# A change to a kernel

A Trainium2 kernel in Tile. Each change is traced through the code before it is run; then its result is given, and at the end why.

## The inputs

From the reference program:

~~~python
kernel_name = 'mk_conv_preact_d4_conv_nchw192_7a8d68'
~~~

The reference program's inputs, by name, type and shape:

~~~text
x: float32 [16, 192, 32, 32]
L0_conv_ln_w: float32 [192]
L0_conv_ln_b: float32 [192]
L0_conv_w_up: float32 [192, 768]
L0_conv_b_up: float32 [768]
L0_conv_conv_k: float32 [384, 4]
L0_conv_conv_b: float32 [384]
L0_conv_w_q: float32 [384, 384]
L0_conv_w_k: float32 [384, 384]
L0_conv_w_i: float32 [1152, 12]
L0_conv_b_i: float32 [12]
L0_conv_w_f: float32 [1152, 12]
L0_conv_b_f: float32 [12]
L0_conv_skip: float32 [384]
L0_conv_mh_w: float32 [384]
L0_conv_mh_b: float32 [384]
L0_conv_w_down: float32 [384, 192]
L0_conv_b_down: float32 [192]
L0_conv_w_lin: float32 [192, 192]
L0_conv_b_lin: float32 [192]
L0_conv_conv2_w: float32 [192, 192, 3, 3]
L0_conv_conv2_b: float32 [192]
L0_conv_bn_g: float32 [192]
L0_conv_bn_b: float32 [192]
L1_conv_preproj_w: float32 [6, 32]
L1_conv_preproj_b: float32 [6]
L1_conv_enc_w: float32 [2, 6, 3]
L1_conv_q_w: float32 [2, 6, 3]
L1_conv_k_w: float32 [2, 6, 3]
L1_conv_q_proj_w: float32 [4, 6]
L1_conv_q_proj_b: float32 [4]
L1_conv_k_proj_w: float32 [4, 6]
L1_conv_k_proj_b: float32 [4]
L1_conv_ln_gamma: float32 [4]
L1_conv_ln_beta: float32 [4]
L1_conv_raw_tau: float32 []
L1_conv_attn_gate: float32 []
L2_conv_w_off: float32 [18, 192, 3, 3]
L2_conv_b_off: float32 [18]
L2_conv_w_def: float32 [192, 1, 3, 3]
L3_conv_w_in: float32 [510, 192, 1, 1]
L3_conv_w_dw: float32 [1020, 1, 3, 3]
L3_conv_fft_w: float32 [510, 1, 1, 2, 2]
L3_conv_w_out: float32 [192, 510, 1, 1]
~~~

## The kernel

This version passes the check below. Parts that the changes do not touch are left out, as marked.

~~~python
import math
from contextlib import ExitStack
from types import SimpleNamespace
import numpy as np
import concourse.bass as bass
import concourse.tile as tile
from concourse import mybir
F32 = mybir.dt.float32
I32 = mybir.dt.int32
AF = mybir.ActivationFunctionType
ALU = mybir.AluOpType
AX = mybir.AxisListType
PSUM = bass.MemoryType.PSUM
ACT = {mybir.EngineType.Activation}
DRAM = bass.MemoryType.DRAM
HW = 1024
HS = 512
def groupstats(nc, pool, mm, cn, x):
    st = pool.tile([96, 2, 2, 6], F32, tag="gnst", name="gnst")
    mv = pool.tile([96, 2, 2], F32, tag="gnmv", name="gnmv")
    for k in range(2):
        for h in range(2):
# ... lines 23 to 28 left out
    gm = pool.tile([96, 2], F32, tag="gngm", name="gngm")
    nc.vector.tensor_copy(gm, pg[:96, 0:2])
    dd = pool.tile([96, 2], F32, tag="gndd", name="gndd")
# ... lines 32 to 38 left out
    rs = pool.tile([96, 2], F32, tag="gnrs", name="gnrs")
    nc.scalar.activation(rs, pv[:96, 0:2], AF.Ln, bias=cn.eps5[:96])
    nc.scalar.activation(rs, rs, AF.Exp, scale=-0.5)
    return gm, rs
def groupnorm(nc, pool, mm, cn, x, out):
    gm, rs = yield from groupstats(nc, pool, mm, cn, x)
    nm = pool.tile([96, 2], F32, tag="gnnm", name="gnnm")
    nc.vector.scalar_tensor_tensor(nm, gm, -1.0, rs, ALU.mult, ALU.mult)
    yield 1.5
    for k in range(2):
        xk = x[k] if len(out[k].shape) == 2 else x[k].rearrange("p (r w) -> p r w", w=32)
        nc.scalar.activation(out[k], xk, AF.Identity, bias=nm[:, k:k + 1], scale=rs[:, k:k + 1])
# ... lines 51 to 53 left out
def const_cols(nc, pool, cn, vals):
    t = pool.tile([128, len(vals)], F32, name="constcols")
    for j, (name, v) in enumerate(vals):
        nc.vector.memset(t[:, j:j + 1], v)
        setattr(cn, name, t[:, j:j + 1])
def load(nc, pool, ap, name, eng=None):
    t = pool.tile(list(ap.shape), F32, name=name)
    (eng or nc.sync).dma_start(t, ap)
    return t
def weave(streams):
    streams = [[s[2] if len(s) > 2 else 0.0, s[1], s[0]] for s in streams]
    while streams:
        s = min(streams, key=lambda s: s[0])
        try:
            s[0] += next(s[2]) / s[1]
        except StopIteration:
            streams.remove(s)
def phase_a(tc, d, ydram, stats, cn, nb):
    nc = tc.nc
    with ExitStack() as ctx:
        wp = ctx.enter_context(tc.tile_pool(name="a_w", bufs=1))
        pp = ctx.enter_context(tc.tile_pool(name="a_ps", bufs=3, space=PSUM))
        def mm(name="mm"):
            return pp.tile([128, 512], F32, tag="mm", name=name, bufs=3)
        se = pp.tile([128, 2, 2, 256], F32, tag="se", name="se", bufs=1)
        def ch(name="ch"):
            return pp.tile([128, 512], F32, tag="ch", name=name, bufs=3)
        dp = ctx.enter_context(tc.tile_pool(name="a_d", bufs=1, space=DRAM))
        gd = dp.tile([2 * nb, 4, 12, 128], F32, name="gd")
        sctx = ctx.enter_context(ExitStack())
        sp = sctx.enter_context(tc.tile_pool(name="a_s", bufs=1))
# ... lines 85 to 87 left out
        wq = wp.tile([128, 3, 384], F32, name="wq")
        nc.sync.dma_start(wq, d["w_q"].rearrange("(k p) n -> p k n", p=128))
        wk = wp.tile([128, 3, 384], F32, name="wk")
        nc.sync.dma_start(wk, d["w_k"].rearrange("(k p) n -> p k n", p=128))
        wqk = sp.tile([128, 6, 44], F32, name="wqk")
        nc.sync.dma_start(wqk, d["w_if"][0:768].rearrange("(k p) n -> p k n", p=128))
        wif = wp.tile([128, 3, 44], F32, name="wif")
        nc.sync.dma_start(wif, d["w_if"][768:1152].rearrange("(k p) n -> p k n", p=128))
        bif = load(nc, wp, d["b_if"], "bif")
        wdown = wp.tile([128, 3, 256], F32, name="wdown")
        nc.sync.dma_start(wdown, d["w_down"].rearrange("(k p) n -> p k n", p=128))
        wlin = load(nc, wp, d["w_lin"], "wlin")
        wc2 = wp.tile([128, 5, 4, 192], F32, name="wc2")
# ... lines 101 to 106 left out
        ones1 = wp.tile([12, 128], F32, name="ones1")
        nc.vector.memset(ones1, 1.0)
        ones2 = wp.tile([128, 2, 128], F32, name="ones2")
        nc.vector.memset(ones2[:, 0, :], 1.0 / 192.0)
        nc.vector.memset(ones2[:, 1, :], 1.0 / 384.0)
        def c192(n):
            return v192[:, :, V192[n]]
        def c128(n, j):
            o = V128[n] + j
            return v128[:, o:o + 1]
        bup = wp.tile([128, 6], F32, name="bup")
# ... lines 118 to 123 left out
        wup2 = wp.tile([128, 2, 768], F32, name="wup2")
        for k in range(2):
            nc.vector.tensor_scalar_mul(wup2[:, k, :], wup[:, k, :], c192("ln_w")[:, k:k + 1])
        wqT = sp.tile([128, 3, 384], F32, name="wqT")
        nc.sync.dma_start(wqT, d["w_qT"].rearrange("(k p) n -> p k n", p=128))
        wkT = sp.tile([128, 3, 384], F32, name="wkT")
        nc.sync.dma_start(wkT, d["w_kT"].rearrange("(k p) n -> p k n", p=128))
        wg = wp.tile([128, 3, 44], F32, name="wg")
# ... lines 132 to 145 left out
        p1 = ctx.enter_context(tc.tile_pool(name="a_1", bufs=1))
        p2 = ctx.enter_context(tc.tile_pool(name="a_2", bufs=2))
        def t512(name):
            return p2.tile([128, HS], F32, tag="t512", name=name, bufs=4)
        v33_ = []
        for i in range(2):
            t = p1.tile([128, 12, 33], F32, name=f"v33{i}")
            nc.vector.memset(t[:, :, 32:33], 1.0)
            v33_.append(t)
        w12 = p1.tile([76, 512], F32, name="w12")
        nc.vector.memset(w12, 0.0)
        qbd = p1.tile([128, 3, 2, 128], F32, name="qbd")
        nc.gpsimd.memset(qbd, 0.0)
        yraw_ = [p1.tile([128, 2, 16, 34], F32, name=f"yraw{i}") for i in range(2)]
        for t in yraw_:
            nc.gpsimd.memset(t, 0.0)
        yt = p1.tile([128, 4, 2, 34, 16], F32, name="yt")
        nc.gpsimd.memset(yt, 0.0)
        bn0 = p1.tile([128, nb, 2, 6], F32, name="bn0")
        bn1 = p1.tile([128, nb, 6], F32, name="bn1")
        cst = p1.tile([128, 3, 132], F32, name="cst")
        SC = 32.0 ** -0.5
        tables = "natural_log_exp_and_others"
        nc.scalar.preload_act_table_set(tables)
        def silu(*aps):
            with tc.manual_schedule(engines=ACT):
                nc.scalar.preload_act_table_set("silu_and_others")
                for ap in aps:
                    nc.scalar.activation(ap, ap, AF.Silu)
                nc.scalar.preload_act_table_set(tables)
        xs = [None] * nb
        prev = SimpleNamespace(xin=None, mc=None)
        def norm192(x):
            st = p2.tile([128, 2, 2, 6], F32, tag="gnst", name="gnst")
            mv = p2.tile([128, 2, 2], F32, tag="gnmv", name="gnmv")
# ... lines 181 to 184 left out
            def groups(name, v):
                p = mm(name)
                for k in range(2):
                    for j, r in ((0, 128), (1, 64)):
                        nc.tensor.matmul(p[:, k:k + 1], g192[:r, j, k, :], v[:r, j:j + 1],
                                         start=(j == 0), stop=(j == 1))
                return p[:, 0:2]
            gm = p2.tile([128, 2], F32, tag="gngm", name="gngm")
            nc.vector.tensor_copy(gm, groups("pgn", mv[:, :, 0]))
            dd = p2.tile([128, 2], F32, tag="gndd", name="gndd")
# ... lines 195 to 197 left out
            rs = p2.tile([128, 2], F32, tag="gnrs", name="gnrs")
# ... lines 199 to 203 left out
        def both(name, w, c0, x):
            p = [mm(name) for _ in range(2)]
            for i in range(2):
                nc.tensor.matmul(p[i], w[:, 0, c0 + i * 128:c0 + (i + 1) * 128], x[:, 0, :], start=True, stop=False)
            for i in range(2):
                r = slice(i * 64, i * 64 + 64)
                nc.tensor.matmul(p[i], w[r, 1, c0 + i * 128:c0 + (i + 1) * 128], x[r, 1, :], start=False, stop=True)
            return p
        def one(name, w, c0, x):
            p = mm(name)
            for k, r in ((0, 128), (1, 64)):
                nc.tensor.matmul(p, w[:r, k, c0:c0 + 128], x[:r, k, :], start=(k == 0), stop=(k == 1))
            return p
        def front(n, o):
            b, hf = n // 2, n % 2
            if hf == 0:
                x = p1.tile([128, 2, HW], F32, tag="x", name="x")
# ... lines 221 to 231 left out
            hn = p2.tile([128, 2, HS], F32, tag="hn", name="hn")
# ... lines 233 to 243 left out
            xin = p2.tile([128, 3, 3 + HS], F32, tag="xin", name="xin")
# ... lines 245 to 249 left out
            xa = p2.tile([128, 3, HS], F32, tag="xa", name="xa")
# ... lines 251 to 262 left out
            lin = p2.tile([128, 2, HS], F32, tag="lin", name="lin")
# ... lines 264 to 272 left out
            gt = p1.tile([44, HS], F32, tag="gt", name="gt")
# ... lines 274 to 276 left out
            gi = p1.tile([12, HS], F32, tag="gi", name="gi")
            nc.vector.tensor_copy(gi, gt[32:44, :])
            gf = gt[0:12, :]
            lf = p1.tile([12, HS], F32, tag="lf", name="lf")
# ... lines 281 to 284 left out
            m_ = p1.tile([12, 1 + HS], F32, tag="m", name="m")
# ... lines 286 to 290 left out
            mc = p2.tile([12, 1], F32, tag="mc", name="mc")
# ... lines 292 to 303 left out
            wt = p1.tile([12, 4, 128], F32, tag="lf", name="wt")
# ... lines 305 to 308 left out
            mch = p1.tile([12, 4], F32, tag="mch", name="mch")
            nc.vector.tensor_copy(mch, w1t[:, :, 0])
            nc.vector.tensor_tensor(w1t, gch, mch.unsqueeze(2).to_broadcast([12, 4, 128]), ALU.add)
            fc = p1.tile([12, 4], F32, tag="fc", name="fc")
# ... lines 313 to 315 left out
            qT = p2.tile([128, 3, HS], F32, tag="qT", name="qT")
            kT = p2.tile([128, 3, HS], F32, tag="kT", name="kT")
            for ct in range(3):
# ... lines 319 to 330 left out
                if ct == 1:
# ... lines 332 to 334 left out
                    wtm = p2.tile([128, 4, 76], F32, tag="wtm", name="wtm")
# ... lines 336 to 340 left out
                    fcb = p2.tile([128, 3, 4], F32, tag="fcb", name="fcb")
# ... lines 342 to 347 left out
        def quotients(c, num, ho):
            cs = slice(c * 128, (c + 1) * 128)
            den = p2.tile([128, 12], F32, tag="den", name="den")
# ... lines 351 to 353 left out
            mu = p2.tile([128, 12], F32, tag="mu", name="mu")
            nc.vector.tensor_reduce(mu, num[:, :, 0:32], AX.X, ALU.add)
            nc.vector.tensor_scalar_mul(mu, mu, 1.0 / 32.0)
            hc = p2.tile([128, 12, 32], F32, tag="hc", name="hc")
# ... lines 358 to 362 left out
            vr = p2.tile([128, 12], F32, tag="vr", name="vr")
# ... lines 364 to 401 left out
        def chunks(n, o):
# ... lines 403 to 406 left out
            for c in range(4):
                cs = slice(c * 128, (c + 1) * 128)
                v33 = v33_[c % 2]
                dm = p2.tile([128, 12, 128], F32, tag="dm", name="dm")
# ... lines 411 to 421 left out
                kw = p1.tile([128, 12, 32], F32, tag="kw", name="kw")
# ... lines 423 to 431 left out
                num = p2.tile([128, 12, 33], F32, tag="num", name="num")
# ... lines 433 to 437 left out
                if not (hf == 1 and c == 3):
# ... lines 439 to 444 left out
                    dc = p1.tile([128, 3, 132], F32, tag="dc", name="dc")
# ... lines 446 to 451 left out
                for ct in range(3):
# ... lines 453 to 459 left out
                    pt = p2.tile([128, 512], F32, tag="pt", name="pt")
# ... lines 461 to 472 left out
                if c == 1:
                    sz = p1.tile([128, 3, HS], F32, tag="sz", name="sz")
# ... lines 475 to 527 left out
        def fronts():
            for n in range(2 * nb):
                yield from front(n, os_[n])
        def recurrences():
            for n in range(2 * nb):
                yield from chunks(n, os_[n])
            yield 3.0
            yield from late.todo
        def convolutions():
            for b in range(nb):
                yield from conv(b)
        weave([(fronts(), 43.6), (recurrences(), 48.5, 1.02), (convolutions(), 14.5, 3.25)])
        nc.sync.dma_start(stats[0:128], bn0)
        for hf in range(2):
            nc.sync.dma_start(stats[128:192, :, hf, :], bn1[hf * 64:hf * 64 + 64])
RV = {"preproj_b": (0, 6), "gamma": (6, 4), "beta": (10, 4), "raw_tau": (14, 1), "gate": (15, 1), "ang": (16, 108)}
def angle_sin(nc, pool, out, v, n, name):
    vi = pool.tile([64, n], I32, name=name + "_i")
    vf = pool.tile([64, n], F32, name=name + "_f")
    nc.vector.tensor_copy(vi, v)
    nc.vector.tensor_copy(vf, vi)
    r = pool.tile([64, n], F32, name=name + "_r")
# ... lines 550 to 557 left out
def circuits(tc, d, cn):
    nc = tc.nc
    with tc.tile_pool(name="q_1", bufs=1) as p1, tc.tile_pool(name="q_2", bufs=4) as p2:
        ang = p1.tile([64, 108], F32, name="ang")
        o, n = RV["ang"]
        nc.sync.dma_start(ang, d["rowvec"][0:1, o:o + n].partition_broadcast(64).rearrange("q o n -> q (o n)"))
        s = p1.tile([64, 108], F32, name="q_s")
        c = p1.tile([64, 108], F32, name="q_c")
        v = p1.tile([64, 108], F32, name="q_v")
        nc.vector.tensor_scalar_mul(v, ang, 0.25 / math.pi)
        angle_sin(nc, p1, s, v, 108, "qs")
        v2 = p1.tile([64, 108], F32, name="q_v2")
# ... lines 570 to 575 left out
        def prod(a, b_, name):
            t = p1.tile([64, 36], F32, name=name)
            nc.vector.tensor_mul(t, a, b_)
            return t
# ... lines 580 to 595 left out
        nq = p1.tile([64, 36], F32, name="q_nq")
        nc.vector.tensor_scalar_mul(nq, gq, -1.0)
        nr = p1.tile([64, 36], F32, name="q_nr")
        nc.vector.tensor_scalar_mul(nr, gr, -1.0)
        def fresh(tag="st"):
            return p2.tile([64, 3, 64], F32, tag=tag, name="qst")
        def gate(st, i, g):
            hi, lo = 1 << i, 32 >> i
            sc_ = slice(g, g + 1)
            def half(x, b_, comp):
                w = x.rearrange("p c (h b l) -> p (c h) b l", h=hi, b=2)
                return w[:, comp * hi:(comp + 2) * hi, b_, :]
            new = fresh()
            tmp = p2.tile([64, 2, 64], F32, tag="tmp", name="qtmp")
# ... lines 610 to 625 left out
                def part(x, c_, t_):
                    return x.rearrange("p k (h c t l) -> p (k h) c t l", h=1 << i, c=2, t=2)[:, :, c_, t_, :]
                def keep(x):
                    return x.rearrange("p k (h c m) -> p (k h) c m", h=1 << i, c=2)[:, :, 0, :]
            else:
                def part(x, c_, t_):
                    return x.rearrange("p k (t m c) -> p k t m c", t=2, c=2)[:, :, t_, :, c_]
                def keep(x):
                    return x.rearrange("p k (m c) -> p (k m) c", c=2)[:, :, 0]
# ... lines 635 to 638 left out
        def pqc(st, which):
            for dpt in range(2):
                for i in range(6):
                    st = gate(st, i, which * 12 + dpt * 6 + i)
                for i in range(6):
                    st = cnot(st, i, (i + 1) % 6)
            return st
        st = fresh()
        nc.vector.memset(st, 0.0)
        nc.vector.tensor_copy(st[:, 1, :], cn.ident[0:64, 0:64])
        enc = pqc(st, 0)
        ekeep = p1.tile([64, 3, 64], F32, name="q_enc")
# ... lines 651 to 655 left out
def phase_b(tc, d, out, ydram, stats, cn, nb):
    nc = tc.nc
    with ExitStack() as ctx:
        wp = ctx.enter_context(tc.tile_pool(name="b_w", bufs=1))
        p1 = ctx.enter_context(tc.tile_pool(name="b_1", bufs=1))
        p2 = ctx.enter_context(tc.tile_pool(name="b_2", bufs=2))
        dp = ctx.enter_context(tc.tile_pool(name="b_d", bufs=1, space=DRAM))
        pp = ctx.enter_context(tc.tile_pool(name="b_ps", bufs=2, space=PSUM))
        def big(name):
            return pp.tile([128, 1024], F32, tag="big", name=name, bufs=2)
        def mm(name):
            return pp.tile([128, 512], F32, tag="mm", name=name, bufs=2)
        def ps(tag):
            return pp.tile([128, 512], F32, tag=tag, name=tag, bufs=1)
        def sb(tag, bufs, n=HW):
            return lambda name: p2.tile([128, n], F32, tag=tag, name=name, bufs=bufs)
        v4, e4, u4 = sb("v4", 5), sb("e4", 3), sb("u4", 3)
        u8 = sb("u8", 2, 2048)
        psit, xp, u384 = sb("psit", 2, HS), sb("xp", 3, HS), sb("u384", 2, 384)
        def pairs(name):
            return p2.tile([128, 2, 192], F32, tag="acc", name=name, bufs=5)
        def xtile(name):
            return p2.tile([96, 2, HW], F32, tag="x", name=name, bufs=2)
        v96 = load(nc, wp, d["v96"], "v96b")
        preproj = load(nc, wp, d["preproj"], "preproj")
        rv = wp.tile([128, 16], F32, name="rv")
        nc.sync.dma_start(rv, d["rowvec"][0:1, 0:16].partition_broadcast(128).rearrange("q o n -> q (o n)"))
        def row(n):
            o, m = RV[n]
            return rv[:, o:o + m]
        zsgn = load(nc, wp, d["zsgn"], "zsgn")
        projT = load(nc, wp, d["projT"], "projT")
        woff = wp.tile([96, 2, 9, 32], F32, name="woff")
        nc.sync.dma_start(woff, d["w_off"].rearrange("(k p) t n -> p k t n", p=96))
        wdef = wp.tile([128, 9, 192], F32, name="wdef")
        nc.sync.dma_start(wdef.rearrange("p t c -> p (t c)"),
                          d["w_def"].partition_broadcast(128).rearrange("q o n -> q (o n)"))
        gridb = wp.tile([128, 8, 18], F32, name="gridb")
        nc.sync.dma_start(gridb.rearrange("p t c -> p (t c)"), d["grid"])
        boff = wp.tile([128, 18], F32, name="boff")
        nc.sync.dma_start(boff, d["b_off"].partition_broadcast(128).rearrange("q n o -> q (n o)"))
        nc.vector.tensor_tensor(gridb, gridb, boff.unsqueeze(1).to_broadcast([128, 8, 18]), ALU.add)
        wdw = wp.tile([128, 24, 4], F32, name="wdw")
# ... lines 699 to 704 left out
        wout = wp.tile([128, 2, 2, 192], F32, name="wout")
        nc.sync.dma_start(wout, d["w_out"])
        win = wp.tile([96, 2, 512], F32, name="win")
        nc.sync.dma_start(win, d["w_in"].rearrange("(k p) a n -> p k (a n)", p=96))
        fft = wp.tile([128, 4, 2, 2], F32, name="fft")
# ... lines 710 to 712 left out
        for w in range(2):
            nc.tensor.matmul(pa[:, w * 4:w * 4 + 4], zsgn, projT[:, w, :], start=True, stop=True)
        amat = wp.tile([128, 2, 52], F32, name="amat")
        nc.vector.memset(amat, 0.0)
        nc.vector.tensor_copy(amat[:, :, 20:24], pa[:, 0:8].rearrange("p (a b) -> p a b", a=2))
        projb = load(nc, wp, d["projb"], "projb")
        tw = wp.tile([128, 8], F32, name="tauw")
        raw = row("raw_tau")
        nc.vector.scalar_tensor_tensor(tw[:, 0:1], raw, -1.0, raw, ALU.mult, ALU.min)
        nc.scalar.activation(tw[:, 1:2], tw[:, 0:1], AF.Exp)
        nc.vector.tensor_scalar_add(tw[:, 2:3], tw[:, 1:2], 1.0)
        nc.scalar.activation(tw[:, 3:4], tw[:, 2:3], AF.Ln)
        nc.vector.tensor_scalar(tw[:, 4:5], tw[:, 2:3], -1.0, 1e-30, ALU.add, ALU.max)
        nc.vector.reciprocal(tw[:, 4:5], tw[:, 4:5])
        nc.vector.tensor_mul(tw[:, 3:4], tw[:, 3:4], tw[:, 4:5])
        nc.vector.tensor_scalar(tw[:, 5:6], tw[:, 2:3], 1.0, None, ALU.is_equal)
        nc.vector.tensor_add(tw[:, 3:4], tw[:, 3:4], tw[:, 5:6])
        nc.vector.tensor_mul(tw[:, 3:4], tw[:, 3:4], tw[:, 1:2])
        nc.vector.tensor_scalar_max(tw[:, 6:7], raw, 0.0)
        nc.vector.tensor_add(tw[:, 3:4], tw[:, 3:4], tw[:, 6:7])
        rtau = wp.tile([128, 2], F32, name="rtau")
# ... lines 734 to 738 left out
        bn = wp.tile([96, 2, 2], F32, name="bnmv")
        bsc = wp.tile([96, 2], F32, name="bnsc")
        bsh = wp.tile([96, 2], F32, name="bnsh")
        for k in range(2):
            nc.vector.bn_aggr(bn[:, k, :], bnst[:, k, :, :, :].rearrange("p b h s -> p (b h s)"))
        nc.scalar.activation(bsc, bn[:, :, 1], AF.Ln, bias=cn.eps5[:96])
        nc.scalar.activation(bsc, bsc, AF.Exp, scale=-0.5)
        nc.vector.tensor_mul(bsc, bsc, v96[:, :, V96["bn_g"]])
        nc.vector.tensor_mul(bsh, bn[:, :, 0], bsc)
        nc.vector.tensor_sub(bsh, v96[:, :, V96["bn_b"]], bsh)
        xpad = p1.tile([96, 2, 34, 34], F32, name="xpad")
        nc.gpsimd.memset(xpad, 0.0)
        pad = p1.tile([128, 2, 4, 34 * 16], F32, name="pad")
        nc.gpsimd.memset(pad, 0.0)
        vo = [p1.tile([128, 8, 96], F32, name=f"vo{i}") for i in range(3)]
        for t in vo:
            nc.vector.memset(t[:, :, 32:64], 1.0)
        qp, kp = (p1.tile([128, 8, 70], F32, name=name) for name in ("qp", "kp"))
        kt_, qt_ = ([p1.tile([128, HW], F32, name=f"{name}{i}") for i in range(2)] for name in ("kt", "qt"))
        for t in [qp, kp] + kt_ + qt_:
            nc.gpsimd.memset(t, 0.0)
        for o in (0, 64):
            nc.vector.memset(qp[:, :, o + 4:o + 5], 1.0)
            nc.vector.memset(kp[:, :, o + 5:o + 6], 1.0)
        zero = e4("zero")
        nc.vector.memset(zero[:35, 0:768], 0.0)
        xg = []
        for i in range(2):
            t = dp.tile([1156, 768], F32, name=f"xg{i}")
# ... lines 768 to 770 left out
        xnd = dp.tile([nb, 192, HW], F32, name="xnd")
        mxd = dp.tile([nb * 3, 2, 8 * 128], F32, name="mxd")
        x1d, x2d, x3d = (dp.tile([nb, 192, HW], F32, name=f"x{i}d") for i in range(1, 4))
        def rows(ap):
            return ap.rearrange("p (r w) -> p r w", w=32)
        left = [SimpleNamespace() for _ in range(nb)]
        done = [nb] + [0] * 5
        g = SimpleNamespace(**locals())
        def stream(i, work):
            for b in range(nb):
                assert done[i] > b
                yield from work(g, b, left[b])
                done[i + 1] = b + 1
        nc.scalar.preload_act_table_set("natural_log_exp_and_others")
        weave([(stream(0, vectors), 87.0), (attention(g), 205.8, 1.27), (offsets(g), 140.5, 2.53),
               (gathers(g), 120.0, 2.91), (stream(3, layer3), 136.9, 3.96)])
def vectors(g, b, left):
    nc, cn, p1, p2, d = g.nc, g.cn, g.p1, g.p2, g.d
    big, mm, v4, row = g.big, g.mm, g.v4, g.row
    x = [v4("xb")[:96] for _ in range(2)]
    xn = [v4("y")[:96] for _ in range(2)]
# ... lines 792 to 795 left out
    for k in range(2):
        nc.scalar.activation(xn[k], xn[k], AF.Identity, bias=g.bsh[:, k:k + 1], scale=g.bsc[:, k:k + 1])
        nc.vector.scalar_tensor_tensor(xn[k], xn[k], 0.01, xn[k], ALU.mult, ALU.max)
        xc = x[k].rearrange("p (n c) -> p c n", c=2)
        nc.vector.tensor_add(xc, xc, xn[k].rearrange("p (c n) -> p c n", c=2))
# ... lines 801 to 805 left out
    pq = mm("pqub")
    for tt in range(8):
        for k in range(2):
            nc.tensor.matmul(pq[:, (tt * 2 + k) * 18:(tt * 2 + k) * 18 + 18],
                             xn[k][:, tt * 128:(tt + 1) * 128], g.preproj, start=True, stop=True)
    yield 10.0
    t1, t2 = v4("vec1"), v4("vec2")
# ... lines 813 to 815 left out
    mu = p1.tile([128, 48], F32, tag="xqm", name="xqm")
    nc.vector.tensor_reduce(mu, xq, AX.X, ALU.add)
    nc.vector.tensor_scalar_mul(mu, mu, 1.0 / 6.0)
    nc.vector.tensor_tensor(xq, xq, mu.unsqueeze(2).to_broadcast([128, 48, 6]), ALU.subtract)
    sq = t2[:, 0:288].rearrange("p (n q) -> p n q", q=6)
    nc.vector.tensor_mul(sq, xq, xq)
    sd = p1.tile([128, 48], F32, tag="xqd", name="xqd")
    nc.vector.tensor_reduce(sd, sq, AX.X, ALU.add)
    nc.vector.tensor_scalar(sd, sd, 1.0 / 5.0, 1e-30, ALU.mult, ALU.max)
    nc.scalar.activation(sd, sd, AF.Ln)
    nc.scalar.activation(sd, sd, AF.Exp, scale=0.5)
    nc.vector.tensor_scalar_add(sd, sd, 1e-6)
    nc.vector.reciprocal(sd, sd)
# ... lines 829 to 831 left out
    with g.tc.manual_schedule(engines=ACT):
        nc.scalar.preload_act_table_set("silu_and_others")
        nc.scalar.activation(xq, xq, AF.Tanh)
        nc.vector.scalar_tensor_tensor(sq, xq, -1.0, xq, ALU.mult, ALU.max)
        nc.scalar.activation(csv[:, :, 1], xq.rearrange("p n q -> p (n q)"), AF.Sin, scale=math.pi / 2)
        nc.scalar.activation(csv[:, :, 0], sq.rearrange("p n q -> p (n q)"), AF.Sin, scale=-math.pi / 2,
                             bias=cn.hpi)
        nc.scalar.preload_act_table_set("natural_log_exp_and_others")
# ... lines 840 to 848 left out
    zr = p1.tile([128, HS], F32, tag="zr", name="zr")
    k8v = k8.rearrange("p (t h) g a -> p t h g a", h=6)
    def products(pr):
        psi = v4("psi").rearrange("p (t h a b) -> p t h a b", t=8, h=2, a=8)
        for hh in range(2):
            nc.vector.tensor_tensor(psi[:, :, hh],
                                    k8v[:, :, pr * 2 + hh, 0, :].unsqueeze(3).to_broadcast([128, 8, 8, 8]),
                                    k8v[:, :, pr * 2 + hh, 1, :].unsqueeze(2).to_broadcast([128, 8, 8, 8]), ALU.mult)
        return psi.rearrange("p t h a b -> p t (h a b)")
    psi = products(0)
    for pr in range(3):
        ps = []
        for hf in range(2):
            pt = mm("ppsi")
            for j in range(4):
                nc.tensor.transpose(pt[:, j * 128:(j + 1) * 128], psi[:, hf * 4 + j, :], cn.ident)
            ps.append(g.psit("psiT"))
            nc.scalar.activation(ps[hf], pt, AF.Identity)
            yield 2.0
        prob = {}
        for w in range(2):
            for hf in range(2):
                pc = big("pcirc")
                for hh in range(2):
                    r = slice(hh * 64, hh * 64 + 64)
                    nc.tensor.matmul(pc[:, hh * HS:(hh + 1) * HS], cn.lqk[r, w, :], ps[hf][r, :], start=True, stop=True)
                prob[w, hf] = v4("prob")
                nc.scalar.activation(prob[w, hf], pc, AF.Square)
                yield 2.0
        pz = mm("pz")
        for hh in range(2):
            o = 20 - (pr * 2 + hh) * 4
            for w in range(2):
                for hf in range(2):
# ... lines 883 to 885 left out
        yield 3.0
        if pr < 2:
            psi = products(pr + 1)
        if pr == 0:
            nc.scalar.activation(zr, pz, AF.Identity, bias=g.projb)
        else:
            nc.vector.tensor_tensor(zr, zr, pz, ALU.add)
        yield 1.0
    pzt = mm("pzt")
    for j in range(4):
        nc.tensor.transpose(pzt[:, j * 128:(j + 1) * 128], zr[:, j * 128:(j + 1) * 128], cn.ident)
    qk = p2.tile([128, 8, 2, 6, 4], F32, tag="qk", name="qk")
    for w in range(2):
        nc.scalar.activation(qk.rearrange("p (f j) w h d -> p f j w (h d)", f=2)[:, :, :, w, :],
                             pzt.rearrange("p (j w f c) -> p w f j c", j=4, w=2, f=2)[:, w, :, :, 0:24], AF.Identity)
    qf = qk.rearrange("p t w h d -> p (t w h) d")
    m4 = p1.tile([128, 96], F32, tag="m4", name="m4")
    nc.vector.tensor_reduce(m4, qf, AX.X, ALU.add)
    nc.vector.tensor_scalar_mul(m4, m4, 0.25)
    nc.vector.tensor_tensor(qf, qf, m4.unsqueeze(2).to_broadcast([128, 96, 4]), ALU.subtract)
    s4 = t2[:, 0:384].rearrange("p (n d) -> p n d", d=4)
    nc.vector.tensor_mul(s4, qf, qf)
    nc.vector.tensor_reduce(m4, s4, AX.X, ALU.add)
    nc.scalar.activation(m4, m4, AF.Ln, scale=0.25, bias=cn.eps5)
    nc.scalar.activation(m4, m4, AF.Exp, scale=-0.5)
    nc.vector.tensor_tensor(qf, qf, m4.unsqueeze(2).to_broadcast([128, 96, 4]), ALU.mult)
    nc.vector.tensor_tensor(qf, qf, row("gamma").unsqueeze(1).to_broadcast([128, 96, 4]), ALU.mult)
    nc.vector.tensor_tensor(qf, qf, row("beta").unsqueeze(1).to_broadcast([128, 96, 4]), ALU.add)
    kn = t2[:, 0:192].rearrange("p (t h d) -> p t h d", t=8, h=6)
    nc.vector.tensor_mul(kn, qk[:, :, 1], qk[:, :, 1])
    kr = p2.tile([128, 8, 6], F32, tag="kr", name="kr")
    nc.vector.tensor_reduce(kr, kn, AX.X, ALU.add)
    nc.vector.tensor_scalar_mul(kr, kr, g.rtau[:, 1:2])
    left.qk, left.kr = qk, kr
    yield 4.0
def attention(g):
    nc, cn, p2 = g.nc, g.cn, g.p2
    big, e4, row, left = g.big, g.e4, g.row, g.left
    pairs = [(b, pr) for b in range(g.nb) for pr in range(3)]
    def rows_of(src, dst):
        pt = big("paug")
        for j in range(8):
            nc.tensor.transpose(pt[:70, j * 128:(j + 1) * 128], src[:, j, :], cn.ident)
        nc.scalar.activation(dst[:70], pt[:70], AF.Identity)
    def largest(i):
        b, pr = pairs[i]
        assert g.done[1] > b
        qk, kr, vo = left[b].qk, left[b].kr, g.vo[pr]
        qp, kp, kT, qT = g.qp, g.kp, g.kt_[i % 2], g.qt_[i % 2]
        xn = g.v4("xn")[:64]
        nc.sync.dma_start(xn, g.xnd[b, pr * 64:pr * 64 + 64, :])
        for hh in range(2):
            h, o = pr * 2 + hh, hh * 64
            nc.vector.tensor_copy(qp[:, :, o:o + 4], qk[:, :, 0, h, :])
            nc.vector.tensor_scalar_mul(kp[:, :, o:o + 4], qk[:, :, 1, h, :], g.rtau[:, 0:1])
            nc.vector.tensor_copy(kp[:, :, o + 4], kr[:, :, h])
        yield 2.0
        rows_of(kp, kT)
        rows_of(qp, qT)
        yield 3.0
        pv = g.mm("pv").rearrange("p (t h e) -> p t h e", t=8, h=2)
        for tt in range(8):
            nc.tensor.transpose(pv[:, tt].rearrange("p h e -> p (h e)"), xn[:, tt * 128:(tt + 1) * 128],
                                cn.ident[:64, :64])
        for hh in range(2):
            nc.scalar.activation(vo[:, :, hh * 64:hh * 64 + 32], pv[:, :, hh, :], AF.Copy, scale=row("gate"))
        yield 2.0
        mx = p2.tile([128, 8, 2, 2], F32, tag="mx", name="mx")
        for tt in range(8):
            for hf in range(2):
                pm = big("pmax").rearrange("p (h s) -> p h s", h=2)
                for hh in range(2):
                    r = slice(hh * 64, hh * 64 + 64)
                    nc.tensor.matmul(pm[:, hh, :], qT[r, tt * 128:(tt + 1) * 128], kT[r, hf * HS:(hf + 1) * HS],
                                     start=True, stop=True)
                nc.vector.tensor_reduce(mx[:, tt, hf, :], pm, AX.X, ALU.max, negate=True)
                yield 1.2
        mq = p2.tile([128, 16], F32, tag="mq", name="mq")
        nc.vector.tensor_tensor(mq.rearrange("p (h t) -> p t h", h=2), mx[:, :, 0, :], mx[:, :, 1, :], ALU.min)
        pm = g.mm("pmq")
        nc.tensor.transpose(pm[:16, 0:128], mq, cn.ident)
        mr = p2.tile([16, 128], F32, tag="mr", name="mr")
        nc.scalar.activation(mr, pm[:16, 0:128], AF.Identity)
        nc.sync.dma_start(g.mxd[i].rearrange("h (t n) -> (h t) n", t=8), mr)
        for hh in range(2):
            nc.sync.dma_start(qT[hh * 64 + 5:hh * 64 + 6, :], g.mxd[i, hh:hh + 1, :])
        yield 1.0
    todo = SimpleNamespace(sums=lambda: None, ends=iter(()))
    def values(i):
        b, pr = pairs[i]
        kT, qT, vo = g.kt_[i % 2], g.qt_[i % 2], g.vo[pr]
        for hf in range(2):
            s = slice(hf * HS, (hf + 1) * HS)
            po = []
            def weigh(tt, pe, po=po):
                if tt == 0:
                    po.append(g.ps("pav"))
                for hh in range(2):
                    nc.tensor.matmul(po[0][hh * 64:hh * 64 + 64], vo[:, tt, hh * 32:hh * 32 + 64],
                                     pe[:, hh * HS:(hh + 1) * HS], start=(tt == 0), stop=(tt == 7))
            last = None
            for tt in range(8):
                ps = big("pscore")
                for hh in range(2):
                    r = slice(hh * 64, hh * 64 + 64)
                    nc.tensor.matmul(ps[:, hh * HS:(hh + 1) * HS], kT[r, tt * 128:(tt + 1) * 128], qT[r, s],
                                     start=True, stop=True)
                pe = e4("pexp")
                nc.scalar.activation(pe, ps, AF.Exp)
                yield 1.2
                if tt == 0:
                    todo.sums()
                else:
                    weigh(*last)
                    if tt == 1:
                        yield from todo.ends
                last = tt, pe
                yield 1.2
            pc = p2.tile([128, HS], F32, tag="pavc", name="pavc", bufs=1)
            rd = p2.tile([128, HS], F32, tag="rd", name="rd", bufs=1)
            parts = [(slice(0, 32), slice(32, 64)), (slice(96, 128), slice(64, 96))]
            def sums(last=last, weigh=weigh, po=po, pc=pc, rd=rd):
                weigh(*last)
                nc.scalar.activation(pc, po[0], AF.Identity)
                for num, den in parts:
                    nc.scalar.activation(rd[num, :], pc[den], AF.Ln)
                    nc.scalar.activation(rd[num, :], rd[num, :], AF.Exp, scale=-1.0)
            def ends(hf=hf, s=s, pc=pc, rd=rd):
                if pr + hf == 0:
                    left[b].x = g.xtile("att")
                att = left[b].x
                for hh, (num, den) in enumerate(parts):
                    h = pr * 2 + hh
                    nc.vector.tensor_tensor(att[(h % 3) * 32:(h % 3) * 32 + 32, h // 3, s], pc[num], rd[num, :],
                                            ALU.mult)
                yield 1.0
                if pr + hf == 3:
                    for k in range(2):
                        x1 = g.v4("x1")[:96]
                        nc.sync.dma_start(x1, g.x1d[b, k * 96:k * 96 + 96, :])
                        nc.vector.tensor_add(att[:, k, :], att[:, k, :], x1)
                        nc.sync.dma_start(g.x2d[b, k * 96:k * 96 + 96, :], att[:, k, :])
                        yield 1.5
                    g.done[2] = b + 1
            todo.sums, todo.ends = sums, ends()
# ... lines 1031 to 1041 left out
def offsets(g):
    for b in range(g.nb):
        assert g.done[2] > b and g.done[3] + 2 > b
        spent = 0.0
        for cost in layer2_offsets(g, b, g.left[b]):
            spent += cost
            yield cost
        g.done[5] = b + 1
        while spent < 140.0:
            spent += 1.0
            yield 1.0
def gathers(g):
    late = SimpleNamespace(tail=iter(()))
    for b in range(g.nb):
        assert g.done[5] > b
        yield from layer2_gathers(g, b, g.left[b], late)
    yield from late.tail
def layer2_offsets(g, b, left):
    nc, cn, p1, p2, mm = g.nc, g.cn, g.p1, g.p2, g.mm
    xpad, x = g.xpad, left.x
    xg = g.xg[b % 2]
    norm = groupnorm(nc, p2, mm, cn, [x[:, k, :] for k in range(2)],
# ... lines 1064 to 1066 left out
    def table(xt, cr, u, t0, n, q):
        dst = bass.AP(tensor=xg.tensor, offset=xg.offset + (u + 128 * t0 + q) * 768 + cr * 192,
                      ap=[[768, 128 - q], [128 * 768, n], [1, 192]])
        nc.sync.dma_start(dst, xt[q:])
    flat = xpad.rearrange("p k r w -> p k (r w)")
    for t2 in range(5):
        n = min(2, 9 - t2 * 2)
        pv = mm("pxt")
        for j in range(n):
            o = 4 + (t2 * 2 + j) * 128
            for k in range(2):
                nc.tensor.transpose(pv[:, (j * 2 + k) * 96:(j * 2 + k) * 96 + 96], flat[:, k, o:o + 128],
                                    cn.ident[:96, :96])
        xt = g.pairs("xt")
        nc.scalar.activation(xt[:, 0:n, :], pv[:, 0:n * 192].rearrange("p (t c) -> p t c", t=n), AF.Identity)
        for cr, sh in enumerate((0, 1, 34, 35)):
            if sh > 4 and t2 == 0:
# ... lines 1084 to 1098 left out
    ot = g.xp("ot")
    nc.scalar.activation(ot, po, AF.Identity)
    yield 2.0
    pf = mm("poff")
    for j in range(4):
        nc.tensor.transpose(pf[:, j * 128:(j + 1) * 128], ot[:, j * 128:(j + 1) * 128], cn.ident)
    yield 4.0
    n = 144
    pos = p1.tile([128, n], F32, tag="pos", name="pos")
# ... lines 1108 to 1110 left out
    nc.vector.tensor_tensor(posv, pfv[:, 1, :, :, 0:18], posv, ALU.add)
    nc.vector.tensor_scalar(pos, pos, -1.0, 32.0, ALU.max, ALU.min)
    fi = p1.tile([128, n], I32, tag="fi", name="fi")
    nc.vector.tensor_copy(fi, pos)
    fl = p1.tile([128, n], F32, tag="fl", name="fl")
    nc.vector.tensor_copy(fl, fi)
    t1 = p1.tile([128, n], F32, tag="t1", name="t1")
# ... lines 1118 to 1122 left out
    iv = p1.tile([128, n // 2], F32, tag="iv", name="iv")
    nc.vector.scalar_tensor_tensor(iv, flv[:, :, 0], 34.0, flv[:, :, 1], ALU.mult, ALU.add)
    ix = p2.tile([128, n // 2], I32, tag="ix", name="ix")
    nc.vector.tensor_scalar_add(ix, iv, 35.0)
    w4 = p2.tile([128, 4, n // 2], F32, tag="w4", name="w4")
    pv_ = pos.rearrange("p (n c) -> p n c", c=2)
    qv_ = t1.rearrange("p (n c) -> p n c", c=2)
    for cr in range(4):
        nc.vector.tensor_mul(w4[:, cr, :], (pv_ if cr // 2 else qv_)[:, :, 0], (pv_ if cr % 2 else qv_)[:, :, 1])
    left.ix, left.w4 = ix, w4
    yield 6.0
def layer2_gathers(g, b, left, late):
    nc, cn, p2, mm = g.nc, g.cn, g.p2, g.mm
    xg, ix, w4 = g.xg[b % 2], left.ix, left.w4
    taps = [(block, t) for block in range(4) for t in range(9)]
    def read(n):
        block, t = taps[n]
        part = []
        for j in range(2):
            c = (block * 2 + j) * 9 + t
            gt = p2.tile([128, 768], F32, tag="gt", name="gt", bufs=6)
            nc.gpsimd.indirect_dma_start(out=gt, out_offset=None, in_=xg,
                                         in_offset=bass.IndirectOffsetOnAxis(ap=ix[:, c:c + 1], axis=0))
            part.append((j, gt, c))
        return part
    def first(part):
        acc = g.pairs("acc")
        for j, gt, c in part:
            nc.scalar.activation(acc[:, j, :], gt[:, 0:192], AF.Copy, scale=w4[:, 0, c:c + 1])
        return acc
    def tail(block, po):
        df = g.u384("df")
        nc.scalar.activation(df, po[:, 0:384], AF.Identity)
        s = slice(block * 256, block * 256 + 256)
        x = g.xp("x2")[:96].rearrange("p (k s) -> p k s", k=2)
        nc.sync.dma_start(x, g.x2d[b, :, s].rearrange("(k p) s -> p k s", p=96))
        yield 1.0
        pt = mm("pdt")[:96].rearrange("p (k s) -> p k s", k=2)
        for k in range(2):
            for j in range(2):
                nc.tensor.transpose(pt[:, k, j * 128:(j + 1) * 128],
                                    df[:, j * 192 + k * 96:j * 192 + k * 96 + 96], cn.ident)
        yield 1.0
        nc.vector.tensor_add(x, x, pt)
# ... lines 1167 to 1191 left out
def layer3(g, b, left):
    nc, cn, p2 = g.nc, g.cn, g.p2
# ... lines 1194 to 1212 left out
    nm = p2.tile([96, 2], F32, tag="gnnm", name="gnnm")
# ... lines 1214 to 1263 left out
            def step(ab, v, dy, out, add, act=False):
                o = ((ab * 2 + gt) * 2 + eo) * 3 + dy
                src, w = g.pad[:, ab, v, dy * 16:dy * 16 + HS], g.wdw[:, o, (1, 2, 0, 3)[v]:(1, 2, 0, 3)[v] + 1]
                if act:
                    nc.scalar.activation(out, src, AF.Copy, scale=w)
                else:
                    nc.vector.scalar_tensor_tensor(out, src, w, add, ALU.mult, ALU.add)
# ... lines 1271 to 1292 left out
    def total(m, s, po):
        xo = g.xp("xo")[:96]
        nc.sync.dma_start(xo, g.x3d[b, m * 96:m * 96 + 96, s])
        xc = xo.rearrange("p (n c) -> p c n", c=2)
        nc.vector.tensor_add(xc, xc, po[:96].rearrange("p (c n) -> p c n", c=2))
        nc.sync.dma_start(g.out[b, m * 96:m * 96 + 96, s], xo)
    for m in range(2):
        for hf in range(2):
# ... lines 1301 to 1308 left out
def network(tc, d, out, nb):
    nc = tc.nc
    with ExitStack() as ctx:
        cp = ctx.enter_context(tc.tile_pool(name="c_1", bufs=1))
        dp = ctx.enter_context(tc.tile_pool(name="c_d", bufs=1, space=DRAM))
        cn = SimpleNamespace()
        cn.ident = load(nc, cp, d["ident"], "ident")
        cn.g6 = load(nc, cp, d["g6"], "g6")
        const_cols(nc, cp, cn, [("eps5", 1e-5), ("one", 1.0), ("lnsc", -0.5 * math.log(32.0)), ("hpi", math.pi / 2)])
        cn.lqk = cp.tile([128, 2, 128], F32, name="lqk")
        ydram = dp.tile([nb, 192, 2, HS], F32, name="ydram")
        stats = dp.tile([192, nb, 2, 6], F32, name="stats")
# ... lines 1321 to 1323 left out
def pack(inp):
# ... lines 1325 to 1332 left out
    def parts(v):
        v = v[last]
        return v.reshape(2, 128, *v.shape[1:]).swapaxes(0, 1)
# ... lines 1336 to 1338 left out
    def c128(v):
        return v.reshape(-1, 128).T
# ... lines 1341 to 1370 left out
    pb[:, :, 0:24] = np.tile(np.stack([L1["q_proj_b"], L1["k_proj_b"]])[:, None], (1, 2, 6))
# ... lines 1372 to 1414 left out
def kernel(**inputs):
    import concourse.bacc as bacc
    from concourse.bass_utils import run_bass_kernel_spmd
    arrays = pack(inputs)
    nb = arrays["x"].shape[0]
    nc = bacc.Bacc("TRN2", target_bir_lowering=False, num_devices=1)
    d = {k: nc.dram_tensor(k + "_in", v.shape, F32, kind="ExternalInput").ap() for k, v in arrays.items()}
    out = nc.dram_tensor("out", [nb, 192, HW], F32, kind="ExternalOutput").ap()
    with tile.TileContext(nc) as tc:
        network(tc, d, out, nb)
    r = run_bass_kernel_spmd(nc, [{k + "_in": v for k, v in arrays.items()}], core_ids=[0])
    return r.results[0]["out"].reshape(nb, 192, 32, 32)
~~~

## The check

Each version is built for the chip and then run in the instruction-level simulator with its race detector on. The run must end, and the outputs must be finite and agree with the reference within bounds. A version can fail by a data race, a semaphore race, a deadlock, NaN or inf, wrong values, a read of memory that it has not written, or a refusal by the build. The simulator fills memory that was never written with NaN and refuses most reads of bytes that still belong to an earlier tile. Tile gives a tile its slot at its first write; tiles of one tag take their slots in the order in which the code first writes them, while other ready work may be reordered; a deadlock over slots is found when the kernel is built. The race detector takes semaphore waits and drains, with what follows from them, as order. Queue order serves between TensorE's matmuls and transposes, except in the row-tile case below; on another engine it does not order a compute instruction's write after an earlier compute instruction's read, whatever the distance. It also counts as data races, when nothing orders them, two engines on one PSUM bank and 32-partition quadrant, reads included; two matmuls from different row tiles of one tiling mode into one bank and quadrant; and two Pool instructions in which different Q7 cores both read or both write the same 16 partitions, the cores being counted from each operand's start partition. A wait on an engine's compute instruction covers its earlier compute instructions. Most reads of SBUF or PSUM bytes last written under another tensor's name are refused, padding included.

## Change 1, to the kernel above

~~~diff
--- before.py
+++ after.py
@@ -750,13 +750,15 @@
         nc.gpsimd.memset(xpad, 0.0)
         pad = p1.tile([128, 2, 4, 34 * 16], F32, name="pad")
         nc.gpsimd.memset(pad, 0.0)
-        vo = [p1.tile([128, 8, 96], F32, name=f"vo{i}") for i in range(3)]
+        vo = [p1.tile([128, 8, 96], F32, name=f"vo{i}") for i in range(2)]
         for t in vo:
             nc.vector.memset(t[:, :, 32:64], 1.0)
         qp, kp = (p1.tile([128, 8, 70], F32, name=name) for name in ("qp", "kp"))
         kt_, qt_ = ([p1.tile([128, HW], F32, name=f"{name}{i}") for i in range(2)] for name in ("kt", "qt"))
         for t in [qp, kp] + kt_ + qt_:
             nc.gpsimd.memset(t, 0.0)
+        kd = p1.tile([128, HS], F32, name="kd")
+        nc.gpsimd.memset(kd, 0.0)
         for o in (0, 64):
             nc.vector.memset(qp[:, :, o + 4:o + 5], 1.0)
             nc.vector.memset(kp[:, :, o + 5:o + 6], 1.0)
@@ -930,7 +932,7 @@
     def largest(i):
         b, pr = pairs[i]
         assert g.done[1] > b
-        qk, kr, vo = left[b].qk, left[b].kr, g.vo[pr]
+        qk, kr, vo = left[b].qk, left[b].kr, g.vo[i % 2]
         qp, kp, kT, qT = g.qp, g.kp, g.kt_[i % 2], g.qt_[i % 2]
         xn = g.v4("xn")[:64]
         nc.sync.dma_start(xn, g.xnd[b, pr * 64:pr * 64 + 64, :])
@@ -941,6 +943,7 @@
             nc.vector.tensor_copy(kp[:, :, o + 4], kr[:, :, h])
         yield 2.0
         rows_of(kp, kT)
+        nc.gpsimd.tensor_sub(g.kd[:70], kT[:70, HS:], kT[:70, :HS])
         rows_of(qp, qT)
         yield 3.0
         pv = g.mm("pv").rearrange("p (t h e) -> p t h e", t=8, h=2)
@@ -950,22 +953,28 @@
         for hh in range(2):
             nc.scalar.activation(vo[:, :, hh * 64:hh * 64 + 32], pv[:, :, hh, :], AF.Copy, scale=row("gate"))
         yield 2.0
-        mx = p2.tile([128, 8, 2, 2], F32, tag="mx", name="mx")
+        mx = p2.tile([128, 2, 8], F32, tag="mx", name="mx")
         for tt in range(8):
-            for hf in range(2):
-                pm = big("pmax").rearrange("p (h s) -> p h s", h=2)
+            pd, pm = None, None
+            for src in (g.kd, kT):
+                pm = big("pmax")
                 for hh in range(2):
                     r = slice(hh * 64, hh * 64 + 64)
-                    nc.tensor.matmul(pm[:, hh, :], qT[r, tt * 128:(tt + 1) * 128], kT[r, hf * HS:(hf + 1) * HS],
+                    nc.tensor.matmul(pm[:, hh * HS:(hh + 1) * HS], qT[r, tt * 128:(tt + 1) * 128], src[r, 0:HS],
                                      start=True, stop=True)
-                nc.vector.tensor_reduce(mx[:, tt, hf, :], pm, AX.X, ALU.max, negate=True)
-                yield 1.2
-        mq = p2.tile([128, 16], F32, tag="mq", name="mq")
-        nc.vector.tensor_tensor(mq.rearrange("p (h t) -> p t h", h=2), mx[:, :, 0, :], mx[:, :, 1, :], ALU.min)
+                if pd is None:
+                    pd, up = pm, e4("up")
+                    nc.scalar.activation(up, pd, AF.Relu)
+                    yield 1.2
+            for hh in range(2):
+                s = slice(hh * HS, (hh + 1) * HS)
+                nc.vector.tensor_tensor_reduce(up[:, s], pm[:, s], up[:, s], 1.0, -3e38, ALU.add, ALU.max,
+                                               mx[:, hh, tt:tt + 1])
+            yield 1.2
         pm = g.mm("pmq")
-        nc.tensor.transpose(pm[:16, 0:128], mq, cn.ident)
+        nc.tensor.transpose(pm[:16, 0:128], mx.rearrange("p h t -> p (h t)"), cn.ident)
         mr = p2.tile([16, 128], F32, tag="mr", name="mr")
-        nc.scalar.activation(mr, pm[:16, 0:128], AF.Identity)
+        nc.scalar.activation(mr, pm[:16, 0:128], AF.Identity, scale=-1.0)
         nc.sync.dma_start(g.mxd[i].rearrange("h (t n) -> (h t) n", t=8), mr)
         for hh in range(2):
             nc.sync.dma_start(qT[hh * 64 + 5:hh * 64 + 6, :], g.mxd[i, hh:hh + 1, :])
@@ -973,7 +982,7 @@
     todo = SimpleNamespace(sums=lambda: None, ends=iter(()))
     def values(i):
         b, pr = pairs[i]
-        kT, qT, vo = g.kt_[i % 2], g.qt_[i % 2], g.vo[pr]
+        kT, qT, vo = g.kt_[i % 2], g.qt_[i % 2], g.vo[i % 2]
         for hf in range(2):
             s = slice(hf * HS, (hf + 1) * HS)
             po = []
~~~

### Trace

1. The hunks, in order.
- Hunk 1a: `vo` goes from three to two `[128, 8, 96]` F32 tiles in `p1`.
- Hunk 1b: new `p1` tile `kd` `[128, 512]` F32, zeroed by `nc.gpsimd.memset`.
- Hunk 2: `largest` takes `g.vo[i % 2]` instead of `g.vo[pr]`.
- Hunk 3: new `nc.gpsimd.tensor_sub` writing `kd[:70]` from the two halves of `kT[:70]`.
- Hunk 4: `mx` becomes `[128, 2, 8]`; per `tt` two `big` PSUM tiles (one against `kd`, one against `kT[:, 0:HS]`), a Relu into an `e4` tile `up`, two `tensor_tensor_reduce` calls into `mx`; `mq` is removed; `mx` is transposed directly; `mr` gets `scale=-1.0`.
- Hunk 5: `values` takes `g.vo[i % 2]`.

2. Space. One `vo` tile is 8·96·4 = 3072 bytes and goes away; `kd` adds 2048 bytes; `mx` shrinks from 128 to 64 bytes and `mq` disappears. SBUF use falls. PSUM tags are the same (among them `big` 2×2 banks, `mm` 2×1, `pav` 1). `g = SimpleNamespace(**locals())` comes after `kd` is defined, so `g.kd` resolves.

3. The arithmetic. For head `hh`, rows of `qT`: o..o+3 hold q, o+4 holds 1, o+5 holds 0 from `qp` (zeroed, never set), rewritten by `rows_of(qp, qT)` over `dst[:70]`. Rows of `kT`: scaled k, `kr`, and 1. With a = score against columns 0..511 and b = score against 512..1023, `pd` = q·(k2 − k1) = b − a; row o+5 of `kd` is 1 − 1 = 0. `up` = relu(b − a), `pm` = a, and a + relu(b − a) = max(a, b). The max over 512 columns is the max over all 1024 keys, up to rounding. The value only shifts the exponent and cancels between numerator and denominator in `pc[num]` times `rd`, so rounding does not reach the output.

4. Layout and sign. Old: `mq` column h·8 + t held min(−max₀, −max₁) = −max. New: `mx.rearrange("p h t -> p (h t)")` puts `mx[:, hh, tt]` at column hh·8 + tt: tt=0 gives 0 and 8, tt=3 gives 3 and 11, tt=7 gives 7 and 15. All 16 columns are written before the transpose. `scale=-1.0` restores the sign. The DMA `"h (t n) -> (h t) n"` sees the same row order as before.

5. Who writes `kd` before it is read? The matmuls read `src[r, 0:HS]` with r = 0:64 and 64:128. Rows 0..69 come from `tensor_sub`, rows 70..127 from the memset under the name `kd`. `kT[:70]` is written by `nc.scalar.activation(dst[:70], pt[:70], ...)` just before. `kd` is single, but it is written and read only within one `largest(i)`; the next write in `largest(i+1)` is a tracked write after the TensorE reads. No unwritten byte is read.

6. Pool neighbours. `tensor_sub` has SBUF operands only, legal for GpSimd, and all start at partition 0, so core k handles partitions 16k..16k+15 for each operand. The memset of `kd` and of `kt_` also start at partition 0: the same core touches the same 16 partitions, which is outside the Q7 rule of the check. The other Pool work nearby, the indirect gathers, touches `gt`, `ix` and `xg`, none of which is `kd` or `kT`.

7. The `vo` rotation. Can `largest(i+1)` overwrite a `vo` that is still to be read? `weigh(*last)` for tt=7 of hf=1 in `values(i)` is deferred into `sums`, traced at `tt == 0` of `values(i+1)`, and reads `vo[i % 2]`. With two tiles `largest(i+2)` writes that same tile. `kT`, `qT` already rotate on `i % 2`, and `values(i+1)` needs `largest(i+1)` traced first, so the driver is expected to run `largest(i+2)` alongside `values(i+1)`. That is presumably why there were three tiles. If the write of `vo` in `largest(i+2)` is traced before `todo.sums()`, the last `weigh` reads the values of another pair. In `largest` the write comes after two yields (2.0 and 3.0); in `values` `todo.sums()` comes after one yield (1.2). Any alternating or cost-weighted interleave from a common start puts `sums` first. The driver, lines 1031 to 1041, is left out, so the interleave cannot be confirmed; the printed yields favour the safe order. Columns 32:64 keep their ones, since writes go to 0:32 and 64:96.

8. Slots of `e4` (3 buffers). Can `up` cause a cycle? In `values`, a `pe` stays live until the next `weigh`, so up to two `pe` are live: at tt, `pe(tt)` is written before `weigh` of `pe(tt-1)`. `up` is live across one `yield 1.2`. Trace order with step alternation: up(0), pe(t), then TTR on up(0), weigh pe(t−1), up(1), pe(t+1). At the write of pe(t), the live set is pe(t−1), up, pe(t): three, which fits. At the write of `up`, at most pe(t−1), pe(t) live plus `up`: three again. A second `up` is never traced before the readers of the first. The `zero` tile is released after the set-up DMAs. Any use of `e4` by `layer3` would lie in lines left out.

9. Slots of `big` (2 buffers). `pd` is read by the Relu before the yield; `pm` is read by both reductions before the next yield. No `big` tile of `largest` has a reader traced after a yield, so it holds none while other streams trace. The second `pm` needs only an earlier tile's readers to finish. The reductions wait on `up`, whose slot comes from step 8, and `up` is written in trace before `pm` is taken, so no cycle between the two tags appears.

10. PSUM banks. Each `big` tile spans two banks; hh=0 (row tile 0) writes columns 0:512, bank one, hh=1 (row tile 64) columns 512:1024, bank two. The Trainium skill, page "PSUM — Partial Sum Buffer", forbids different row tiles in one bank at once; these are separate banks. ScalarE reads `pd`, VectorE reads `pm`: distinct tiles, in distinct banks while both are live, and the reductions wait for the Relu through `up`. Each matmul writes 512 fp32 with `start=True, stop=True`.

11. The new VectorE instruction. It has one PSUM tensor input (`pm[:, s]`) and one SBUF input, meeting that page's limit of one PSUM input. The output `up[:, s]` coincides exactly with its input. The accumulator output is fp32 `[128, 1]`, seeded −3e38, finite in fp32. The argument order of `tensor_tensor_reduce`, and whether the build accepts add with max, the Trainium skill does not say; this call is new to the printed kernel. Relu sits in every table set per the page "ScalarE: Activation LUTs", so no table trouble follows.

12. Removed block: `tensor_reduce` and the `mq` min. Their ordering toward the transpose is replaced by the transpose's own read of `mx`, which depends on the reductions.

13. Weighing. No certain fault shows in the printed lines. The riskiest access is the write of `vo[i % 2]` against the deferred `weigh(*last)`, closed by `todo.sums()` at `tt == 0` after one yield against two yields in `largest`; failing that, wrong values. Next come a build refusal of `tensor_tensor_reduce` and pressure on `e4` from any unseen users. The forecast is a pass.

Verdict before the run: it passes the check (chance of passing: 62 in 100).

### Result

The version passed the check. It also gave the right result on a Trainium2 chip.

## Why change 1 passed

A near version read memory that it had not written, or went out of bounds:

~~~text
RuntimeError: Attempt to read data for sbuf tensor kd_20671 (id: 2416) accessed memory that's potentially conflicting with
  - yt_826 (line 162, 
~~~

From that version to this one:

~~~diff
--- before.py
+++ after.py
@@ -759,4 +759,5 @@
             nc.gpsimd.memset(t, 0.0)
         kd = p1.tile([128, HS], F32, name="kd")
+        nc.gpsimd.memset(kd, 0.0)
         for o in (0, 64):
             nc.vector.memset(qp[:, :, o + 4:o + 5], 1.0)
~~~

The easiest place to break is the new tile `kd`. `nc.gpsimd.tensor_sub(g.kd[:70], kT[:70, HS:], kT[:70, :HS])` writes partitions 0 to 69 only, but the matmul reads `src[r, 0:HS]` with `r = slice(hh * 64, hh * 64 + 64)`, so for `hh = 1` it reads partitions 64 to 127. Rows 70 to 127, 58 partitions, get no write from the subtraction. `nc.gpsimd.memset(kd, 0.0)` writes them once under the name `kd`, and nothing rewrites them.

The near version lacks only that line. Its message names `kd_20671` as the tensor read and `yt_826` as the conflict: the bytes still belonged to `yt` of `phase_a`. The message does not name the instruction; the only read of `kd` past row 69 that the change adds is the `hh = 1` matmul with `src` = `g.kd`. The rule comes from the check and the message: most reads of bytes last written under another tensor's name are refused. The same 64-row reads of `kT` and `qT` in the earlier kernel are covered by the memset over `[qp, kp] + kt_ + qt_`.

On a chip, rows 70 to 127 of `qT` are zero, so finite leftovers would add nothing, while a NaN or inf pattern would spoil the maximum; not run for the near version.

The trace in hindsight. Step 5 decided it: rows 0 to 69 come from `tensor_sub`, rows 70 to 127 from the memset under the name `kd`. Step 13 ranked the `vo[i % 2]` write as the riskiest access and left `kd` out, though the near run failed there. Step 7 rested on a guess about the left-out driver, step 8 on an assumed alternation, step 11 on an unknown builder call. The pass settles all three for this version: the deferred `weigh(*last)` got the right `vo`, three `e4` slots sufficed, and the build took `tensor_tensor_reduce` with add and max.

To carry over. When a change adds a tile that is filled over part of its partitions (`[:70]`) and read by a matmul over a wider slice (64:128), compare the two ranges and find the line that writes the remaining rows under that tile's own name before the first read.
